# A change to a kernel

A Trainium2 kernel in Tile for eight cores. Each change is traced through the code before it is run; then its result is given, and at the end why.

## The inputs

From the reference program:

~~~python
kernel_name = 'mk_xattn_ffn_d1_seqx_r8_9e84fe'
~~~

The reference program's inputs, by name, type and shape, before any split over the cores:

~~~text
x: bfloat16 [4, 256, 256]
ctx_1024: bfloat16 [4, 256, 128]
L0_xattn_Wq: bfloat16 [256, 2048]
L0_xattn_Wk: bfloat16 [128, 2048]
L0_xattn_Wv: bfloat16 [128, 2048]
L0_xattn_Wo: bfloat16 [2048, 256]
L0_xattn_gq: bfloat16 [128]
L0_xattn_gk: bfloat16 [128]
L0_ffn_W_fc: bfloat16 [1024, 256]
L0_ffn_W_proj: bfloat16 [256, 1024]
~~~

## The kernel

This version passes the check below.

~~~python
import numpy as np
import concourse.bass as bass
import concourse.tile as tile
from concourse import mybir
from concourse.libnrt import (
    PhysicalAddress,
    get_dma_mask_from_physical,
    logical_to_physical_core_id,
)
F32 = mybir.dt.float32
BF16 = mybir.dt.bfloat16
ACT = mybir.ActivationFunctionType
OP = mybir.AluOpType
AX = mybir.AxisListType
ALL = ("core_a", "core_b", "hbm")
BATCH = ("core_a", "core_b")
GROUP = [list(range(8))]
P = 128
HH = 8
def input_shard_spec():
    return {
        "x": (BATCH, None, None),
        "ctx_1024": (BATCH, None, None),
        "L0_xattn_Wq": (None, "hbm"),
        "L0_xattn_Wk": (None, "hbm"),
        "L0_xattn_Wv": (None, "hbm"),
        "L0_xattn_Wo": ("hbm", None),
        "L0_ffn_W_fc": (ALL, None),
        "L0_ffn_W_proj": (None, ALL),
    }
def _peer(arm, rank):
    lg = arm.logical - arm.logical % 8 + rank
    phys = logical_to_physical_core_id(lg, arm.node_id_4, trn_type="TRN2")
    pa = PhysicalAddress.from_phys(phys)
    return pa, get_dma_mask_from_physical(arm.pa.phys, phys)
def _inc_to_rank0(rank):
    return 0 if rank == 0 else 16 if rank < 4 else 8
def kernel(tc, ins, outs):
    nc = tc.nc
    x, ctx = ins["x"], ins["ctx_1024"]
    Wq, Wk, Wv, Wo = (ins["L0_xattn_" + k] for k in ("Wq", "Wk", "Wv", "Wo"))
    gq, gk = ins["L0_xattn_gq"], ins["L0_xattn_gk"]
    Wfc, Wproj = ins["L0_ffn_W_fc"], ins["L0_ffn_W_proj"]
    out = outs[0]
    from contextlib import ExitStack
    with ExitStack() as es:
        sb = es.enter_context(tc.sbuf_pool(name="sb", bufs=1))
        wk2 = es.enter_context(tc.sbuf_pool(name="wk2", bufs=2))
        big = es.enter_context(tc.psum_pool(name="big", bufs=2))
        sm = es.enter_context(tc.psum_pool(name="sm", bufs=3))
        x_sb = sb.tile([P, 2, 256], BF16, name="x_sb")
        c_sb = sb.tile([P, 2, 128], BF16, name="c_sb")
        wq_sb = sb.tile([P, 2, 1024], BF16, name="wq_sb")
        wk_sb = sb.tile([P, 1024], BF16, name="wk_sb")
        wv_sb = sb.tile([P, 1024], BF16, name="wv_sb")
        wo_sb = sb.tile([P, 8, 256], BF16, name="wo_sb")
        wf_sb = sb.tile([P, 512], BF16, name="wf_sb")
        g_sb = sb.tile([P, 2], BF16, name="g_sb")
        wg = sb.tile([P, 8, 512], BF16, name="wg")
        wmine = sb.tile([P, 512], BF16, name="wmine")
        recv = sb.tile([P, 256], BF16, name="recv")
        part = sb.tile([P, 256], BF16, name="part")
        gat = sb.tile([P, 8, 256], BF16, name="gat")
        yout = sb.tile([P, 256], BF16, name="yout")
        pid = nc.sync.partition_id()
        own = (pid % 2) * P
        nc.sync.dma_start(out=x_sb[:, 0, :], in_=x[0, bass.ds(P - own, P), :])
        nc.sync.dma_start(out=x_sb[:, 1, :], in_=x[0, bass.ds(own, P), :])
        nc.scalar.dma_start(out=c_sb[:], in_=ctx[0].rearrange("(c p) d -> p c d", p=P))
        nc.scalar.dma_start(out=wk_sb[:], in_=Wk[:, :])
        nc.gpsimd.dma_start(out=wf_sb[:, 0:256], in_=Wfc[:, :])
        nc.gpsimd.dma_start(
            out=wf_sb[:, 256:512].rearrange("p (t h) -> p t h", t=2),
            in_=Wproj.rearrange("(t p) h -> p t h", p=P),
        )
        nc.sync.dma_start(out=wq_sb[:], in_=Wq.rearrange("(c p) n -> p c n", p=P))
        nc.gpsimd.dma_start(out=g_sb[:, 0:1], in_=gq.rearrange("(p o) -> p o", o=1))
        nc.gpsimd.dma_start(out=g_sb[:, 1:2], in_=gk.rearrange("(p o) -> p o", o=1))
        nc.sync.dma_start(out=wv_sb[:], in_=Wv[:, :])
        nc.sync.dma_start(out=wo_sb[:], in_=Wo.rearrange("(h p) n -> p h n", p=P))
        ident = sb.tile([P, P], BF16, name="ident")
        ones = sb.tile([P, P], BF16, name="ones")
        selw = sb.tile([P, 240], BF16, name="selw")
        back = sb.tile([P, 8, P], BF16, name="back")
        eps5 = sb.tile([P, 1], F32, name="eps5")
        epsf = sb.tile([P, 1], F32, name="epsf")
        epsq = sb.tile([P, 1], F32, name="epsq")
        nc.vector.memset(ones[:], 1.0)
        nc.vector.memset(selw[:], 0.0)
        nc.vector.memset(selw[:, 112:128], 1.0)
        nc.vector.memset(eps5[:], 1e-5)
        nc.vector.memset(epsf[:], float(np.finfo(np.float32).eps))
        nc.vector.memset(epsq[:], 128 * 1e-5)
        nc.gpsimd.affine_select(
            out=ident[:], in_=ones[:], pattern=[[-1, P]], compare_op=OP.is_equal,
            fill=0.0, base=0, channel_multiplier=1,
        )
        nc.vector.memset(back[:], 1.0)
        nc.gpsimd.affine_select(
            out=back[:], in_=back[:], pattern=[[-16, 8], [0, P]], compare_op=OP.is_equal,
            fill=0.0, base=0, channel_multiplier=1,
        )
        v_sb = sb.tile([P, 2, 8, 129], BF16, name="v_sb")
        nc.gpsimd.memset(v_sb[:, :, :, 128:129], 1.0)
        nc.gpsimd.memset(gat[:], 0.0)
        cT = sb.tile([P, 256], BF16, name="cT")
        ps = sm.tile([P, 256], BF16, name="ps_c", tag="sm")
        for c in range(2):
            nc.tensor.transpose(ps[:, c * P:(c + 1) * P], c_sb[:, c, :], ident[:])
        nc.vector.tensor_copy(cT[:], ps[:])
        st = sb.tile([P, 2, 6], F32, name="st")
        mv = sb.tile([P, 2, 2], F32, name="mv")
        rs = sb.tile([P, 2], F32, name="rs")
        xn = sb.tile([P, 2, 256], BF16, name="xn")
        for t in range(2):
            nc.vector.bn_stats(st[:, t, :], x_sb[:, t, :])
            nc.vector.bn_aggr(mv[:, t, :], st[:, t, :])
        nc.scalar.activation(rs[:], mv[:, :, 1], ACT.Ln, bias=eps5[:])
        nc.scalar.activation(rs[:], rs[:], ACT.Exp, scale=-0.5)
        xT = sb.tile([P, 2, 256], BF16, name="xT")
        psx = sm.tile([P, 2, 256], BF16, name="ps_x", tag="sm")
        for t in range(2):
            nc.vector.tensor_scalar(
                xn[:, t, :], x_sb[:, t, :], mv[:, t, 0:1], rs[:, t:t + 1],
                OP.subtract, OP.mult,
            )
            for c in range(2):
                nc.tensor.transpose(
                    psx[:, c, t * P:(t + 1) * P], xn[:, t, c * P:(c + 1) * P], ident[:]
                )
        nc.vector.tensor_copy(xT[:], psx[:])
        gg = sb.tile([P, 1], F32, name="gg")
        nc.vector.tensor_tensor(gg[:], g_sb[:, 0:1], g_sb[:, 1:2], OP.mult)
        kT = sb.tile([P, 8, 256], BF16, name="kT")
        sqk = sb.tile([P, 8, 256], BF16, name="sqk")
        rk = sb.tile([P, 16], F32, name="rk")
        psk2 = sm.tile([P, 16], F32, name="psk2", tag="sm")
        for g in range(2):
            pk = big.tile([P, 4, 256], F32, name="pk", tag="big")
            for j in range(4):
                h = 4 * g + j
                nc.tensor.matmul(pk[:, j, :], wk_sb[:, h * P:(h + 1) * P], cT[:],
                                 start=True, stop=True)
            nc.scalar.activation(sqk[:, 4 * g:4 * g + 4, :], pk[:], ACT.Square)
            nc.vector.tensor_scalar(kT[:, 4 * g:4 * g + 4, :], pk[:], gg[:], None, OP.mult)
            for j in range(4):
                h = 4 * g + j
                for c in range(2):
                    i = 2 * h + c
                    nc.tensor.matmul(psk2[:, i:i + 1], sqk[:, h, c * P:(c + 1) * P],
                                     ones[:, 0:1], start=True, stop=True)
        nc.scalar.activation(rk[:], psk2[:], ACT.Ln, bias=eps5[:], scale=1.0 / 128)
        nc.scalar.activation(rk[:], rk[:], ACT.Exp, scale=-0.5)
        qraw = sb.tile([P, 8, 256], BF16, name="qraw")
        sqq = sb.tile([P, 8, 256], BF16, name="sqq")
        qT = sb.tile([P, 8, 256], BF16, name="qT")
        rq = sb.tile([P, 256], F32, name="rq")
        rqb = sb.tile([P, 256], BF16, name="rqb")
        psq2 = sm.tile([P, 256], F32, name="psq2", tag="sm")
        for g in range(2):
            pq = big.tile([P, 4, 256], F32, name="pq", tag="big")
            for j in range(4):
                h = 4 * g + j
                for c in range(2):
                    nc.tensor.matmul(pq[:, j, :], wq_sb[:, c, h * P:(h + 1) * P],
                                     xT[:, c, :], start=c == 0, stop=c == 1)
            gs = slice(4 * g, 4 * g + 4)
            nc.scalar.copy(qraw[:, gs, :], pq[:])
            nc.vector.tensor_tensor(sqq[:, gs, :], qraw[:, gs, :], qraw[:, gs, :], OP.mult)
            for j in range(4):
                h = 4 * g + j
                nc.tensor.matmul(psq2[:], selw[:, 112 - 16 * h:240 - 16 * h], sqq[:, h, :],
                                 start=h == 0, stop=h == 7)
        nc.scalar.activation(rq[:], psq2[:], ACT.Ln, bias=epsq[:])
        nc.scalar.activation(rqb[:], rq[:], ACT.Exp, scale=-0.5)
        for g in range(2):
            pb = big.tile([P, 4, 256], F32, name="pb", tag="big")
            gs = slice(4 * g, 4 * g + 4)
            for j in range(4):
                nc.tensor.matmul(pb[:, j, :], back[:, 4 * g + j, :], rqb[:],
                                 start=True, stop=True)
            nc.vector.tensor_tensor(qT[:, gs, :], pb[:], qraw[:, gs, :], OP.mult)
        for c in range(2):
            pv = big.tile([P, 8, 128], F32, name="pv", tag="big")
            for s in range(2):
                nc.tensor.matmul(pv[:, 4 * s:4 * s + 4, :], cT[:, c * P:(c + 1) * P],
                                 wv_sb[:, s * 512:(s + 1) * 512], start=True, stop=True)
            nc.vector.tensor_copy(v_sb[:, c, :, 0:128], pv[:])
        pT = sb.tile([P, 8, 2, 256], BF16, name="pT")
        for j in range(4):
            pS = big.tile([P, 2, 2, 256], F32, name="pS", tag="big")
            for i in range(2):
                h = 2 * j + i
                for c in range(2):
                    nc.tensor.matmul(pS[:, i, c, :], kT[:, h, c * P:(c + 1) * P], qT[:, h, :],
                                     start=True, stop=True)
                    nc.scalar.activation(pT[:, h, c, :], pS[:, i, c, :], ACT.Exp,
                                         scale=rk[:, 2 * h + c:2 * h + c + 1])
        w3 = wf_sb[:].rearrange("p (g e) -> p g e", e=64)
        sc = sb.tile([P, 8], F32, name="sc")
        scb = sb.tile([P, 8], BF16, name="scb")
        thr = sb.tile([P, 8], F32, name="thr")
        nthr = sb.tile([P, 8], F32, name="nthr")
        nc.vector.tensor_reduce(sc[:], w3, AX.X, OP.add, apply_absolute_value=True)
        nc.vector.tensor_scalar(scb[:], sc[:], 1.0 / 64, 1e-8, OP.mult, OP.max)
        nc.vector.tensor_scalar(thr[:], scb[:], 0.501953125, None, OP.mult)
        nc.vector.tensor_scalar(nthr[:], scb[:], -0.501953125, None, OP.mult)
        wp = sb.tile([P, 8, 64], BF16, name="wp")
        wn = sb.tile([P, 8, 64], BF16, name="wn")
        wt = sb.tile([P, 8, 64], BF16, name="wt")
        bc8 = [P, 8, 64]
        nc.vector.tensor_tensor(wp[:], w3, thr[:].unsqueeze(2).broadcast_to(bc8), OP.is_gt)
        nc.vector.tensor_tensor(wn[:], w3, nthr[:].unsqueeze(2).broadcast_to(bc8), OP.is_lt)
        nc.vector.tensor_tensor(wp[:], wp[:], wn[:], OP.subtract)
        nc.vector.tensor_tensor(wt[:], wp[:], scb[:].unsqueeze(2).broadcast_to(bc8), OP.mult)
        wtf = wt[:].rearrange("p g e -> p (g e)")
        psw = sm.tile([P, 512], BF16, name="psw", tag="sm")
        for i in range(4):
            nc.tensor.transpose(psw[:, i * P:(i + 1) * P], wtf[:, i * P:(i + 1) * P], ident[:])
        nc.vector.tensor_copy(wmine[:], psw[:])
        cc = es.enter_context(tc.collective(
            replica_groups=GROUP, shared_outs=[wg[:], recv[:], gat[:]], sems=3))
        inc = cc.remote_dma_broadcast_einops(
            wg[:], wmine[:], remote_sem=cc.sems[0], repeat="R p f -> S p R f")
        cc.wait_inc(cc.sems[0], inc, acquire=[wg[:]])
        on = sb.tile([P, 2, 8, P], BF16, name="on")
        oT = sb.tile([P, 2, 8, P], BF16, name="oT")
        rc = sb.tile([P, 2, 8], F32, name="rc")
        x2 = sb.tile([P, 256], F32, name="x2")
        for t in range(2):
            po = sm.tile([P, 256], F32, name="po", tag="po", bufs=1)
            for g in range(2):
                pa = big.tile([P, 4, 256], F32, name="pa", tag="big")
                gs = slice(4 * g, 4 * g + 4)
                for j in range(4):
                    h = 4 * g + j
                    for c in range(2):
                        nc.tensor.matmul(pa[:, j, 0:129], pT[:, h, c, t * P:(t + 1) * P],
                                         v_sb[:, c, h, :], start=c == 0, stop=c == 1)
                nc.vector.reciprocal(rc[:, t, gs], pa[:, :, 128])
                nc.vector.tensor_tensor(
                    on[:, t, gs, :], pa[:, :, 0:128],
                    rc[:, t, gs].unsqueeze(2).broadcast_to([P, 4, P]), OP.mult)
                pt = sm.tile([P, 4, P], BF16, name="pt", tag="sm")
                for j in range(4):
                    nc.tensor.transpose(pt[:, j, :], on[:, t, 4 * g + j, :], ident[:])
                nc.scalar.copy(oT[:, t, gs, :], pt[:])
                for j in range(4):
                    h = 4 * g + j
                    nc.tensor.matmul(po[:], oT[:, t, h, :], wo_sb[:, h, :],
                                     start=h == 0, stop=h == 7)
            if t == 0:
                nc.vector.tensor_copy(part[:], po[:])
                for arm in tc.SwitchCoreId([mybir.EngineType.Pool], n=256):
                    pa_, mask = _peer(arm, (arm.logical % 8) ^ 1)
                    cc.remote_dma(recv[:], part[:], remote_sem=cc.sems[1], pid=pa_.pnc,
                                  routing_id=pa_.rid, dma_engine_mask=mask)
                cc.wait_inc(cc.sems[1], 16, acquire=[recv[:]])
            else:
                nc.vector.tensor_tensor(x2[:], po[:], x_sb[:, 1, :], OP.add)
        nc.vector.tensor_tensor(x2[:], x2[:], recv[:], OP.add)
        st2 = sb.tile([P, 6], F32, name="st2")
        mv2 = sb.tile([P, 2], F32, name="mv2")
        rs2 = sb.tile([P, 1], F32, name="rs2")
        xn2 = sb.tile([P, 256], BF16, name="xn2")
        xT2 = sb.tile([P, 2, P], BF16, name="xT2")
        nc.vector.bn_stats(st2[:], x2[:])
        nc.vector.bn_aggr(mv2[:], st2[:])
        nc.scalar.activation(rs2[:], mv2[:, 1:2], ACT.Ln, bias=eps5[:])
        nc.scalar.activation(rs2[:], rs2[:], ACT.Exp, scale=-0.5)
        nc.vector.tensor_scalar(xn2[:], x2[:], mv2[:, 0:1], rs2[:], OP.subtract, OP.mult)
        psx2 = sm.tile([P, 2, P], BF16, name="psx2", tag="sm")
        for c in range(2):
            nc.tensor.transpose(psx2[:, c, :], xn2[:, c * P:(c + 1) * P], ident[:])
        nc.vector.tensor_copy(xT2[:], psx2[:])
        ph = big.tile([P, 8, P], F32, name="ph", tag="big")
        rl = sb.tile([P, 8, P], BF16, name="rl")
        h2 = sb.tile([P, 8, P], BF16, name="h2")
        h4 = sb.tile([P, 8, P], BF16, name="h4")
        py = sm.tile([P, 256], F32, name="py", tag="sm")
        pss = sm.tile([P, 1], F32, name="pss", tag="po", bufs=1)
        for g in range(2):
            gs = slice(4 * g, 4 * g + 4)
            for j in range(4):
                r = 4 * g + j
                for c in range(2):
                    nc.tensor.matmul(ph[:, r, :], wg[:, r, c * P:(c + 1) * P], xT2[:, c, :],
                                     start=c == 0, stop=c == 1)
            nc.scalar.activation(rl[:, gs, :], ph[:, gs, :], ACT.Relu)
            nc.vector.tensor_tensor(h2[:, gs, :], rl[:, gs, :], rl[:, gs, :], OP.mult)
            nc.vector.tensor_tensor(h4[:, gs, :], h2[:, gs, :], h2[:, gs, :], OP.mult)
        for r in range(8):
            nc.tensor.matmul(py[:], h2[:, r, :], wg[:, r, 256:512], start=r == 0, stop=r == 7)
        for r in range(8):
            nc.tensor.matmul(pss[:], h4[:, r, :], ones[:, 0:1], start=r == 0, stop=r == 7)
        rf = sb.tile([P, 1], F32, name="rf")
        nc.scalar.activation(rf[:], pss[:], ACT.Ln, bias=epsf[:], scale=1.0 / 1024)
        nc.scalar.activation(rf[:], rf[:], ACT.Exp, scale=-0.5)
        nc.vector.scalar_tensor_tensor(yout[:], py[:], rf[:], x2[:], OP.mult, OP.add)
        nc.vector.tensor_copy(gat[:, 0, :], yout[:])
        for arm in tc.SwitchCoreId([mybir.EngineType.Pool], n=256):
            rank = arm.logical % 8
            if rank == 0:
                cc.wait_inc(cc.sems[2], sum(map(_inc_to_rank0, range(8))), acquire=[gat[:]])
            else:
                pa_, mask = _peer(arm, 0)
                assert bin(mask).count("1") == _inc_to_rank0(rank)
                cc.remote_dma(gat[:, rank, :], yout[:], remote_sem=cc.sems[2], pid=pa_.pnc,
                              routing_id=pa_.rid, dma_engine_mask=mask)
        nc.sync.dma_start(
            out=out[:, :, :].flatten().rearrange("(r p d) -> p r d", p=P, d=256), in_=gat[:])
~~~

## The check

Each version is built for the chip and then run in the instruction-level simulator with its race detector on. The run must end, and the outputs must be finite and agree with the reference within bounds. A version can fail by a data race, a semaphore race, a deadlock, NaN or inf, wrong values, a read of memory that it has not written, or a refusal by the build. The simulator fills memory that was never written with NaN and refuses most reads of bytes that still belong to an earlier tile. Tile gives a tile its slot at its first write; tiles of one tag take their slots in the order in which the code first writes them, while other ready work may be reordered; a deadlock over slots is found when the kernel is built.

## Change 1, to the kernel above

~~~diff
--- before.py
+++ after.py
@@ -12,11 +12,11 @@
 ACT = mybir.ActivationFunctionType
 OP = mybir.AluOpType
 AX = mybir.AxisListType
+ET = mybir.EngineType
 ALL = ("core_a", "core_b", "hbm")
 BATCH = ("core_a", "core_b")
 GROUP = [list(range(8))]
 P = 128
-HH = 8
 def input_shard_spec():
     return {
         "x": (BATCH, None, None),
@@ -42,270 +42,335 @@
     gq, gk = ins["L0_xattn_gq"], ins["L0_xattn_gk"]
     Wfc, Wproj = ins["L0_ffn_W_fc"], ins["L0_ffn_W_proj"]
     out = outs[0]
+    V, S, T, G = nc.vector, nc.scalar, nc.tensor, nc.gpsimd
     from contextlib import ExitStack
     with ExitStack() as es:
         sb = es.enter_context(tc.sbuf_pool(name="sb", bufs=1))
-        wk2 = es.enter_context(tc.sbuf_pool(name="wk2", bufs=2))
-        big = es.enter_context(tc.psum_pool(name="big", bufs=2))
-        sm = es.enter_context(tc.psum_pool(name="sm", bufs=3))
-        x_sb = sb.tile([P, 2, 256], BF16, name="x_sb")
-        c_sb = sb.tile([P, 2, 128], BF16, name="c_sb")
-        wq_sb = sb.tile([P, 2, 1024], BF16, name="wq_sb")
-        wk_sb = sb.tile([P, 1024], BF16, name="wk_sb")
-        wv_sb = sb.tile([P, 1024], BF16, name="wv_sb")
-        wo_sb = sb.tile([P, 8, 256], BF16, name="wo_sb")
-        wf_sb = sb.tile([P, 512], BF16, name="wf_sb")
-        g_sb = sb.tile([P, 2], BF16, name="g_sb")
-        wg = sb.tile([P, 8, 512], BF16, name="wg")
-        wmine = sb.tile([P, 512], BF16, name="wmine")
-        recv = sb.tile([P, 256], BF16, name="recv")
-        part = sb.tile([P, 256], BF16, name="part")
-        gat = sb.tile([P, 8, 256], BF16, name="gat")
-        yout = sb.tile([P, 256], BF16, name="yout")
-        pid = nc.sync.partition_id()
-        own = (pid % 2) * P
-        nc.sync.dma_start(out=x_sb[:, 0, :], in_=x[0, bass.ds(P - own, P), :])
-        nc.sync.dma_start(out=x_sb[:, 1, :], in_=x[0, bass.ds(own, P), :])
-        nc.scalar.dma_start(out=c_sb[:], in_=ctx[0].rearrange("(c p) d -> p c d", p=P))
-        nc.scalar.dma_start(out=wk_sb[:], in_=Wk[:, :])
-        nc.gpsimd.dma_start(out=wf_sb[:, 0:256], in_=Wfc[:, :])
-        nc.gpsimd.dma_start(
-            out=wf_sb[:, 256:512].rearrange("p (t h) -> p t h", t=2),
-            in_=Wproj.rearrange("(t p) h -> p t h", p=P),
-        )
-        nc.sync.dma_start(out=wq_sb[:], in_=Wq.rearrange("(c p) n -> p c n", p=P))
-        nc.gpsimd.dma_start(out=g_sb[:, 0:1], in_=gq.rearrange("(p o) -> p o", o=1))
-        nc.gpsimd.dma_start(out=g_sb[:, 1:2], in_=gk.rearrange("(p o) -> p o", o=1))
+        pp = es.enter_context(tc.psum_pool(name="pp", bufs=8))
+        def bank(name, shape, dt=F32):
+            return pp.tile(shape, dt, name=name, tag="b")
+        def st(name, shape, dt=BF16):
+            return sb.tile(shape, dt, name=name)
+        x_sb = st("x_sb", [P, 2, 256])
+        c_sb = st("c_sb", [P, 2, 128])
+        wq_sb = st("wq_sb", [P, 2, 1024])
+        wk_sb = st("wk_sb", [P, 1024])
+        wv_sb = st("wv_sb", [P, 1024])
+        wo_sb = st("wo_sb", [P, 8, 256])
+        wf_sb = st("wf_sb", [P, 512])
+        g_sb = st("g_sb", [P, 2])
+        wg = st("wg", [P, 8, 512])
+        wmine = st("wmine", [P, 512])
+        recv = st("recv", [P, 256])
+        part = st("part", [P, 256])
+        gat = st("gat", [P, 8, 256])
+        es.enter_context(tc.manual_schedule(
+            engines={ET.PE, ET.Activation, ET.DVE, ET.Pool, ET.SP}))
+        nc.sync.dma_start(out=x_sb[:], in_=x[0].rearrange("(t p) d -> p t d", p=P))
+        S.dma_start(out=c_sb[:], in_=ctx[0].rearrange("(c p) d -> p c d", p=P))
+        S.dma_start(out=wk_sb[:], in_=Wk[:, :])
+        wqv = Wq.rearrange("(c p) n -> p c n", p=P)
+        for g in range(2):
+            nc.sync.dma_start(out=wq_sb[:, :, g * 512:(g + 1) * 512],
+                              in_=wqv[:, :, g * 512:(g + 1) * 512])
+        S.preload_act_table_set("natural_log_exp_and_others")
+        ident = st("ident", [P, P])
+        ones = st("ones", [P, P])
+        selw = st("selw", [P, 240])
+        back = st("back", [P, 8, P])
+        epsk = st("epsk", [P, 1], F32)
+        epsq = st("epsq", [P, 1], F32)
+        G.memset(ones[:], 1.0)
+        G.affine_select(out=ident[:], in_=ones[:], pattern=[[-1, P]], compare_op=OP.is_equal,
+                        fill=0.0, base=0, channel_multiplier=1)
+        G.dma_start(out=g_sb[:, 0:1], in_=gq.rearrange("(p o) -> p o", o=1))
+        G.dma_start(out=g_sb[:, 1:2], in_=gk.rearrange("(p o) -> p o", o=1))
         nc.sync.dma_start(out=wv_sb[:], in_=Wv[:, :])
+        G.dma_start(out=wf_sb[:, 0:256], in_=Wfc[:, :])
+        G.dma_start(out=wf_sb[:, 256:512].rearrange("p (t h) -> p t h", t=2),
+                    in_=Wproj.rearrange("(t p) h -> p t h", p=P))
         nc.sync.dma_start(out=wo_sb[:], in_=Wo.rearrange("(h p) n -> p h n", p=P))
-        ident = sb.tile([P, P], BF16, name="ident")
-        ones = sb.tile([P, P], BF16, name="ones")
-        selw = sb.tile([P, 240], BF16, name="selw")
-        back = sb.tile([P, 8, P], BF16, name="back")
-        eps5 = sb.tile([P, 1], F32, name="eps5")
-        epsf = sb.tile([P, 1], F32, name="epsf")
-        epsq = sb.tile([P, 1], F32, name="epsq")
-        nc.vector.memset(ones[:], 1.0)
-        nc.vector.memset(selw[:], 0.0)
-        nc.vector.memset(selw[:, 112:128], 1.0)
-        nc.vector.memset(eps5[:], 1e-5)
-        nc.vector.memset(epsf[:], float(np.finfo(np.float32).eps))
-        nc.vector.memset(epsq[:], 128 * 1e-5)
-        nc.gpsimd.affine_select(
-            out=ident[:], in_=ones[:], pattern=[[-1, P]], compare_op=OP.is_equal,
-            fill=0.0, base=0, channel_multiplier=1,
-        )
-        nc.vector.memset(back[:], 1.0)
-        nc.gpsimd.affine_select(
-            out=back[:], in_=back[:], pattern=[[-16, 8], [0, P]], compare_op=OP.is_equal,
-            fill=0.0, base=0, channel_multiplier=1,
-        )
-        v_sb = sb.tile([P, 2, 8, 129], BF16, name="v_sb")
-        nc.gpsimd.memset(v_sb[:, :, :, 128:129], 1.0)
-        nc.gpsimd.memset(gat[:], 0.0)
-        cT = sb.tile([P, 256], BF16, name="cT")
-        ps = sm.tile([P, 256], BF16, name="ps_c", tag="sm")
+        G.affine_select(out=back[:], in_=ones[:].unsqueeze(1).broadcast_to([P, 8, P]),
+                        pattern=[[-16, 8], [0, P]], compare_op=OP.is_equal,
+                        fill=0.0, base=0, channel_multiplier=1)
+        v_sb = st("v_sb", [P, 2, 8, 129])
+        G.memset(v_sb[:, :, :, 128:129], 1.0)
+        V.memset(selw[:], 0.0)
+        V.memset(selw[:, 112:128], 1.0)
+        V.memset(epsk[:], 1e-5)
+        V.memset(epsq[:], 65536.0 * 128 * 1e-10)
+        half = nc.vector.partition_id() % 2
+        cT = st("cT", [P, 256])
+        ps = bank("ps_c", [P, 256], BF16)
         for c in range(2):
-            nc.tensor.transpose(ps[:, c * P:(c + 1) * P], c_sb[:, c, :], ident[:])
-        nc.vector.tensor_copy(cT[:], ps[:])
-        st = sb.tile([P, 2, 6], F32, name="st")
-        mv = sb.tile([P, 2, 2], F32, name="mv")
-        rs = sb.tile([P, 2], F32, name="rs")
-        xn = sb.tile([P, 2, 256], BF16, name="xn")
+            T.transpose(ps[:, c * P:(c + 1) * P], c_sb[:, c, :], ident[:])
+        V.tensor_copy(cT[:], ps[:])
+        xsum = st("xsum", [P, 2], F32)
+        xj = st("xj", [P, 2, 256])
+        xn = st("xn", [P, 2, 256])
         for t in range(2):
-            nc.vector.bn_stats(st[:, t, :], x_sb[:, t, :])
-            nc.vector.bn_aggr(mv[:, t, :], st[:, t, :])
-        nc.scalar.activation(rs[:], mv[:, :, 1], ACT.Ln, bias=eps5[:])
-        nc.scalar.activation(rs[:], rs[:], ACT.Exp, scale=-0.5)
-        xT = sb.tile([P, 2, 256], BF16, name="xT")
-        psx = sm.tile([P, 2, 256], BF16, name="ps_x", tag="sm")
+            S.activation(xj[:, t, :], x_sb[:, t, :], ACT.Copy, accum_out=xsum[:, t:t + 1])
         for t in range(2):
-            nc.vector.tensor_scalar(
-                xn[:, t, :], x_sb[:, t, :], mv[:, t, 0:1], rs[:, t:t + 1],
-                OP.subtract, OP.mult,
-            )
+            slot = 1 - half if t == 0 else half
+            V.tensor_scalar(xn[:, bass.ds(slot, 1), :], x_sb[:, t:t + 1, :], 256.0, xsum[:, t:t + 1],
+                            OP.mult, OP.subtract)
+        xT = st("xT", [P, 2, 2, P])
+        sqx = st("sqx", [P, 2, 2, P])
+        def x_transpose(t):
+            psx = bank("psx", [P, 2, P], BF16)
             for c in range(2):
-                nc.tensor.transpose(
-                    psx[:, c, t * P:(t + 1) * P], xn[:, t, c * P:(c + 1) * P], ident[:]
-                )
-        nc.vector.tensor_copy(xT[:], psx[:])
-        gg = sb.tile([P, 1], F32, name="gg")
-        nc.vector.tensor_tensor(gg[:], g_sb[:, 0:1], g_sb[:, 1:2], OP.mult)
-        kT = sb.tile([P, 8, 256], BF16, name="kT")
-        sqk = sb.tile([P, 8, 256], BF16, name="sqk")
-        rk = sb.tile([P, 16], F32, name="rk")
-        psk2 = sm.tile([P, 16], F32, name="psk2", tag="sm")
-        for g in range(2):
-            pk = big.tile([P, 4, 256], F32, name="pk", tag="big")
-            for j in range(4):
-                h = 4 * g + j
-                nc.tensor.matmul(pk[:, j, :], wk_sb[:, h * P:(h + 1) * P], cT[:],
-                                 start=True, stop=True)
-            nc.scalar.activation(sqk[:, 4 * g:4 * g + 4, :], pk[:], ACT.Square)
-            nc.vector.tensor_scalar(kT[:, 4 * g:4 * g + 4, :], pk[:], gg[:], None, OP.mult)
+                T.transpose(psx[:, c, :], xn[:, t, c * P:(c + 1) * P], ident[:])
+            V.tensor_copy(xT[:, t], psx[:])
+            V.scalar_tensor_tensor(sqx[:, t], xT[:, t], 0.5e-5, xT[:, t], OP.mult, OP.mult)
+        kraw = st("kraw", [P, 8, 256])
+        sqk = st("sqk", [P, 8, 256])
+        kT = st("kT", [P, 8, 256])
+        qraw = st("qraw", [P, 2, 8, P])
+        sqq = st("sqq", [P, 2, 8, P])
+        qT = st("qT", [P, 2, 8, P])
+        def k_mm(j):
+            pk = bank("pk", [P, 2, 256])
+            for i in range(2):
+                h = 2 * j + i
+                T.matmul(pk[:, i, :], wk_sb[:, h * P:(h + 1) * P], cT[:], start=True, stop=True)
+            hs = slice(2 * j, 2 * j + 2)
+            S.copy(kraw[:, hs, :], pk[:])
+            V.tensor_tensor(sqk[:, hs, :], kraw[:, hs, :], kraw[:, hs, :], OP.mult)
+        def q_mm(t, g):
+            pq = bank("pq", [P, 4, P])
             for j in range(4):
                 h = 4 * g + j
                 for c in range(2):
-                    i = 2 * h + c
-                    nc.tensor.matmul(psk2[:, i:i + 1], sqk[:, h, c * P:(c + 1) * P],
-                                     ones[:, 0:1], start=True, stop=True)
-        nc.scalar.activation(rk[:], psk2[:], ACT.Ln, bias=eps5[:], scale=1.0 / 128)
-        nc.scalar.activation(rk[:], rk[:], ACT.Exp, scale=-0.5)
-        qraw = sb.tile([P, 8, 256], BF16, name="qraw")
-        sqq = sb.tile([P, 8, 256], BF16, name="sqq")
-        qT = sb.tile([P, 8, 256], BF16, name="qT")
-        rq = sb.tile([P, 256], F32, name="rq")
-        rqb = sb.tile([P, 256], BF16, name="rqb")
-        psq2 = sm.tile([P, 256], F32, name="psq2", tag="sm")
-        for g in range(2):
-            pq = big.tile([P, 4, 256], F32, name="pq", tag="big")
-            for j in range(4):
-                h = 4 * g + j
-                for c in range(2):
-                    nc.tensor.matmul(pq[:, j, :], wq_sb[:, c, h * P:(h + 1) * P],
-                                     xT[:, c, :], start=c == 0, stop=c == 1)
+                    T.matmul(pq[:, j, :], wq_sb[:, c, h * P:(h + 1) * P], xT[:, t, c, :],
+                             start=c == 0, stop=c == 1)
             gs = slice(4 * g, 4 * g + 4)
-            nc.scalar.copy(qraw[:, gs, :], pq[:])
-            nc.vector.tensor_tensor(sqq[:, gs, :], qraw[:, gs, :], qraw[:, gs, :], OP.mult)
-            for j in range(4):
-                h = 4 * g + j
-                nc.tensor.matmul(psq2[:], selw[:, 112 - 16 * h:240 - 16 * h], sqq[:, h, :],
-                                 start=h == 0, stop=h == 7)
-        nc.scalar.activation(rq[:], psq2[:], ACT.Ln, bias=epsq[:])
-        nc.scalar.activation(rqb[:], rq[:], ACT.Exp, scale=-0.5)
-        for g in range(2):
-            pb = big.tile([P, 4, 256], F32, name="pb", tag="big")
+            S.copy(qraw[:, t, gs, :], pq[:])
+            V.tensor_tensor(sqq[:, t, gs, :], qraw[:, t, gs, :], qraw[:, t, gs, :], OP.mult)
+        def sel(h):
+            return selw[:, 112 - 16 * h:240 - 16 * h]
+        x_transpose(0)
+        for j in range(4):
+            k_mm(j)
+        gg = st("gg", [P, 1], F32)
+        V.tensor_tensor(gg[:], g_sb[:, 0:1], g_sb[:, 1:2], OP.mult)
+        psk2 = bank("psk2", [P, 256])
+        for h in range(8):
+            T.matmul(psk2[:], sel(h), sqk[:, h, :], start=h == 0, stop=h == 7)
+        rk = st("rk", [P, 256], F32)
+        rkb = st("rkb", [P, 256])
+        S.activation(rk[:], psk2[:], ACT.Ln, bias=epsk[:], scale=1.0 / 128)
+        S.activation(rkb[:], rk[:], ACT.Exp, scale=-0.5)
+        rq = st("rq", [P, 2, P], F32)
+        rqb = st("rqb", [P, 2, P])
+        def q_norm(t):
+            psq2 = bank("psq2", [P, P])
+            for c in range(2):
+                T.matmul(psq2[:], ones[:], sqx[:, t, c, :], start=c == 0, stop=False)
+            for h in range(8):
+                T.matmul(psq2[:], sel(h), sqq[:, t, h, :], start=False, stop=h == 7)
+            S.activation(rq[:, t], psq2[:], ACT.Ln, bias=epsq[:])
+            S.activation(rqb[:, t], rq[:, t], ACT.Exp, scale=-0.5)
+        def k_scale(j):
+            pb = bank("pbk", [P, 2, 256])
+            for i in range(2):
+                T.matmul(pb[:, i, :], back[:, 2 * j + i, :], rkb[:], start=True, stop=True)
+            hs = slice(2 * j, 2 * j + 2)
+            V.scalar_tensor_tensor(kT[:, hs, :], pb[:], gg[:], kraw[:, hs, :], OP.mult, OP.mult)
+        def q_scale(t, g):
+            pb = bank("pbq", [P, 4, P])
             gs = slice(4 * g, 4 * g + 4)
             for j in range(4):
-                nc.tensor.matmul(pb[:, j, :], back[:, 4 * g + j, :], rqb[:],
-                                 start=True, stop=True)
-            nc.vector.tensor_tensor(qT[:, gs, :], pb[:], qraw[:, gs, :], OP.mult)
-        for c in range(2):
-            pv = big.tile([P, 8, 128], F32, name="pv", tag="big")
-            for s in range(2):
-                nc.tensor.matmul(pv[:, 4 * s:4 * s + 4, :], cT[:, c * P:(c + 1) * P],
-                                 wv_sb[:, s * 512:(s + 1) * 512], start=True, stop=True)
-            nc.vector.tensor_copy(v_sb[:, c, :, 0:128], pv[:])
-        pT = sb.tile([P, 8, 2, 256], BF16, name="pT")
-        for j in range(4):
-            pS = big.tile([P, 2, 2, 256], F32, name="pS", tag="big")
+                T.matmul(pb[:, j, :], back[:, 4 * g + j, :], rqb[:, t], start=True, stop=True)
+            V.tensor_tensor(qT[:, t, gs, :], pb[:], qraw[:, t, gs, :], OP.mult)
+        def v_mm(c, s):
+            pv = bank("pv", [P, 4, P])
+            T.matmul(pv[:], cT[:, c * P:(c + 1) * P], wv_sb[:, s * 512:(s + 1) * 512],
+                     start=True, stop=True)
+            S.copy(v_sb[:, c, 4 * s:4 * s + 4, 0:128], pv[:])
+        pT = st("pT", [P, 2, 8, 2, P])
+        def scores(t, j):
+            pS = bank("pS", [P, 2, 2, P])
             for i in range(2):
                 h = 2 * j + i
                 for c in range(2):
-                    nc.tensor.matmul(pS[:, i, c, :], kT[:, h, c * P:(c + 1) * P], qT[:, h, :],
-                                     start=True, stop=True)
-                    nc.scalar.activation(pT[:, h, c, :], pS[:, i, c, :], ACT.Exp,
-                                         scale=rk[:, 2 * h + c:2 * h + c + 1])
+                    T.matmul(pS[:, i, c, :], kT[:, h, c * P:(c + 1) * P], qT[:, t, h, :],
+                             start=True, stop=True)
+            S.activation(pT[:, t, 2 * j:2 * j + 2], pS[:], ACT.Exp)
+        q_mm(0, 0)
+        q_mm(0, 1)
+        k_scale(0)
+        q_norm(0)
+        k_scale(1)
+        q_scale(0, 0)
+        k_scale(2)
+        q_scale(0, 1)
+        k_scale(3)
+        x_transpose(1)
+        v_mm(0, 0)
+        v_mm(1, 0)
+        scores(0, 0)
+        scores(0, 1)
+        q_mm(1, 0)
+        q_mm(1, 1)
+        v_mm(0, 1)
+        v_mm(1, 1)
+        scores(0, 2)
+        scores(0, 3)
+        q_norm(1)
         w3 = wf_sb[:].rearrange("p (g e) -> p g e", e=64)
-        sc = sb.tile([P, 8], F32, name="sc")
-        scb = sb.tile([P, 8], BF16, name="scb")
-        thr = sb.tile([P, 8], F32, name="thr")
-        nthr = sb.tile([P, 8], F32, name="nthr")
-        nc.vector.tensor_reduce(sc[:], w3, AX.X, OP.add, apply_absolute_value=True)
-        nc.vector.tensor_scalar(scb[:], sc[:], 1.0 / 64, 1e-8, OP.mult, OP.max)
-        nc.vector.tensor_scalar(thr[:], scb[:], 0.501953125, None, OP.mult)
-        nc.vector.tensor_scalar(nthr[:], scb[:], -0.501953125, None, OP.mult)
-        wp = sb.tile([P, 8, 64], BF16, name="wp")
-        wn = sb.tile([P, 8, 64], BF16, name="wn")
-        wt = sb.tile([P, 8, 64], BF16, name="wt")
+        sc = st("sc", [P, 8], F32)
+        scb = st("scb", [P, 8])
+        thr = st("thr", [P, 8], F32)
+        nthr = st("nthr", [P, 8], F32)
+        V.tensor_reduce(sc[:], w3, AX.X, OP.add, apply_absolute_value=True)
+        G.tensor_scalar(scb[:], sc[:], 1.0 / 64, 1e-8, OP.mult, OP.max)
+        G.tensor_scalar(thr[:], scb[:], 0.501953125, None, OP.mult)
+        G.tensor_scalar(nthr[:], scb[:], -0.501953125, None, OP.mult)
+        wp = st("wp", [P, 8, 64])
+        wn = st("wn", [P, 8, 64])
+        wt = st("wt", [P, 8, 64])
         bc8 = [P, 8, 64]
-        nc.vector.tensor_tensor(wp[:], w3, thr[:].unsqueeze(2).broadcast_to(bc8), OP.is_gt)
-        nc.vector.tensor_tensor(wn[:], w3, nthr[:].unsqueeze(2).broadcast_to(bc8), OP.is_lt)
-        nc.vector.tensor_tensor(wp[:], wp[:], wn[:], OP.subtract)
-        nc.vector.tensor_tensor(wt[:], wp[:], scb[:].unsqueeze(2).broadcast_to(bc8), OP.mult)
+        G.tensor_tensor(wp[:], w3, thr[:].unsqueeze(2).broadcast_to(bc8), OP.is_gt)
+        G.tensor_tensor(wn[:], w3, nthr[:].unsqueeze(2).broadcast_to(bc8), OP.is_lt)
+        G.tensor_tensor(wp[:], wp[:], wn[:], OP.subtract)
+        G.tensor_tensor(wt[:], wp[:], scb[:].unsqueeze(2).broadcast_to(bc8), OP.mult)
+        G.memset(gat[:], 0.0)
         wtf = wt[:].rearrange("p g e -> p (g e)")
-        psw = sm.tile([P, 512], BF16, name="psw", tag="sm")
+        psw = bank("psw", [P, 512], BF16)
         for i in range(4):
-            nc.tensor.transpose(psw[:, i * P:(i + 1) * P], wtf[:, i * P:(i + 1) * P], ident[:])
-        nc.vector.tensor_copy(wmine[:], psw[:])
+            T.transpose(psw[:, i * P:(i + 1) * P], wtf[:, i * P:(i + 1) * P], ident[:])
+        V.tensor_copy(wmine[:], psw[:])
         cc = es.enter_context(tc.collective(
             replica_groups=GROUP, shared_outs=[wg[:], recv[:], gat[:]], sems=3))
         inc = cc.remote_dma_broadcast_einops(
             wg[:], wmine[:], remote_sem=cc.sems[0], repeat="R p f -> S p R f")
+        on = st("on", [P, 2, 8, P])
+        oT = st("oT", [P, 2, 8, P])
+        rc = st("rc", [P, 2, 8], F32)
+        HG = [(0, 3), (3, 6), (6, 8)]
+        def av(t, k):
+            a, b = HG[k]
+            n = b - a
+            pa = bank("pa", [P, n, 129])
+            for h in range(a, b):
+                for c in range(2):
+                    T.matmul(pa[:, h - a, :], pT[:, t, h, c, :], v_sb[:, c, h, :],
+                             start=c == 0, stop=c == 1)
+            V.reciprocal(rc[:, t, a:b], pa[:, :, 128])
+            V.tensor_tensor(on[:, t, a:b, :], pa[:, :, 0:128],
+                            rc[:, t, a:b].unsqueeze(2).broadcast_to([P, n, P]), OP.mult)
+        def o_tr(t, k):
+            a, b = HG[k]
+            n = b - a
+            pt = bank("pt", [P, n, P], BF16)
+            for h in range(a, b):
+                T.transpose(pt[:, h - a, :], on[:, t, h, :], ident[:])
+            V.tensor_copy(oT[:, t, a:b, :], pt[:])
+        def wo(t, po, k):
+            a, b = HG[k]
+            for h in range(a, b):
+                T.matmul(po[:], oT[:, t, h, :], wo_sb[:, h, :], start=h == 0, stop=h == 7)
+        po0 = bank("po0", [P, 256])
+        av(0, 0)
+        q_scale(1, 0)
+        av(0, 1)
+        q_scale(1, 1)
+        av(0, 2)
+        o_tr(0, 0)
+        scores(1, 0)
+        o_tr(0, 1)
+        scores(1, 1)
+        o_tr(0, 2)
+        wo(0, po0, 0)
+        scores(1, 2)
+        wo(0, po0, 1)
+        wo(0, po0, 2)
+        scores(1, 3)
+        V.tensor_copy(part[:], po0[:])
+        for arm in tc.SwitchCoreId([ET.Pool], n=256):
+            pa_, mask = _peer(arm, (arm.logical % 8) ^ 1)
+            cc.remote_dma(recv[:], part[:], remote_sem=cc.sems[1], pid=pa_.pnc,
+                          routing_id=pa_.rid, dma_engine_mask=mask)
+        cc.wait_inc(cc.sems[1], 16, acquire=[recv[:]])
+        po1 = bank("po1", [P, 256])
+        av(1, 0)
+        av(1, 1)
+        o_tr(1, 0)
+        av(1, 2)
+        wo(1, po1, 0)
+        o_tr(1, 1)
+        wo(1, po1, 1)
+        o_tr(1, 2)
+        wo(1, po1, 2)
+        xr = st("xr", [P, 1, 256], F32)
+        V.tensor_tensor(xr[:], x_sb[:, bass.ds(half, 1), :], recv[:].unsqueeze(1), OP.add)
+        x2 = st("x2", [P, 256], F32)
+        x2s = st("x2s", [P, 1], F32)
+        V.tensor_tensor_reduce(x2[:], po1[:], xr[:, 0, :], 1.0, 0.0, OP.add, OP.add, x2s[:])
+        xn2 = st("xn2", [P, 256])
+        xT2 = st("xT2", [P, 2, P])
+        V.tensor_scalar(xn2[:], x2[:], 256.0, x2s[:], OP.mult, OP.subtract)
+        psx2 = bank("psx2", [P, 2, P], BF16)
+        for c in range(2):
+            T.transpose(psx2[:, c, :], xn2[:, c * P:(c + 1) * P], ident[:])
+        V.tensor_copy(xT2[:], psx2[:])
         cc.wait_inc(cc.sems[0], inc, acquire=[wg[:]])
-        on = sb.tile([P, 2, 8, P], BF16, name="on")
-        oT = sb.tile([P, 2, 8, P], BF16, name="oT")
-        rc = sb.tile([P, 2, 8], F32, name="rc")
-        x2 = sb.tile([P, 256], F32, name="x2")
-        for t in range(2):
-            po = sm.tile([P, 256], F32, name="po", tag="po", bufs=1)
-            for g in range(2):
-                pa = big.tile([P, 4, 256], F32, name="pa", tag="big")
-                gs = slice(4 * g, 4 * g + 4)
-                for j in range(4):
-                    h = 4 * g + j
-                    for c in range(2):
-                        nc.tensor.matmul(pa[:, j, 0:129], pT[:, h, c, t * P:(t + 1) * P],
-                                         v_sb[:, c, h, :], start=c == 0, stop=c == 1)
-                nc.vector.reciprocal(rc[:, t, gs], pa[:, :, 128])
-                nc.vector.tensor_tensor(
-                    on[:, t, gs, :], pa[:, :, 0:128],
-                    rc[:, t, gs].unsqueeze(2).broadcast_to([P, 4, P]), OP.mult)
-                pt = sm.tile([P, 4, P], BF16, name="pt", tag="sm")
-                for j in range(4):
-                    nc.tensor.transpose(pt[:, j, :], on[:, t, 4 * g + j, :], ident[:])
-                nc.scalar.copy(oT[:, t, gs, :], pt[:])
-                for j in range(4):
-                    h = 4 * g + j
-                    nc.tensor.matmul(po[:], oT[:, t, h, :], wo_sb[:, h, :],
-                                     start=h == 0, stop=h == 7)
-            if t == 0:
-                nc.vector.tensor_copy(part[:], po[:])
-                for arm in tc.SwitchCoreId([mybir.EngineType.Pool], n=256):
-                    pa_, mask = _peer(arm, (arm.logical % 8) ^ 1)
-                    cc.remote_dma(recv[:], part[:], remote_sem=cc.sems[1], pid=pa_.pnc,
-                                  routing_id=pa_.rid, dma_engine_mask=mask)
-                cc.wait_inc(cc.sems[1], 16, acquire=[recv[:]])
-            else:
-                nc.vector.tensor_tensor(x2[:], po[:], x_sb[:, 1, :], OP.add)
-        nc.vector.tensor_tensor(x2[:], x2[:], recv[:], OP.add)
-        st2 = sb.tile([P, 6], F32, name="st2")
-        mv2 = sb.tile([P, 2], F32, name="mv2")
-        rs2 = sb.tile([P, 1], F32, name="rs2")
-        xn2 = sb.tile([P, 256], BF16, name="xn2")
-        xT2 = sb.tile([P, 2, P], BF16, name="xT2")
-        nc.vector.bn_stats(st2[:], x2[:])
-        nc.vector.bn_aggr(mv2[:], st2[:])
-        nc.scalar.activation(rs2[:], mv2[:, 1:2], ACT.Ln, bias=eps5[:])
-        nc.scalar.activation(rs2[:], rs2[:], ACT.Exp, scale=-0.5)
-        nc.vector.tensor_scalar(xn2[:], x2[:], mv2[:, 0:1], rs2[:], OP.subtract, OP.mult)
-        psx2 = sm.tile([P, 2, P], BF16, name="psx2", tag="sm")
-        for c in range(2):
-            nc.tensor.transpose(psx2[:, c, :], xn2[:, c * P:(c + 1) * P], ident[:])
-        nc.vector.tensor_copy(xT2[:], psx2[:])
-        ph = big.tile([P, 8, P], F32, name="ph", tag="big")
-        rl = sb.tile([P, 8, P], BF16, name="rl")
-        h2 = sb.tile([P, 8, P], BF16, name="h2")
-        h4 = sb.tile([P, 8, P], BF16, name="h4")
-        py = sm.tile([P, 256], F32, name="py", tag="sm")
-        pss = sm.tile([P, 1], F32, name="pss", tag="po", bufs=1)
-        for g in range(2):
-            gs = slice(4 * g, 4 * g + 4)
-            for j in range(4):
-                r = 4 * g + j
+        st2 = st("st2", [P, 6], F32)
+        mv2 = st("mv2", [P, 2], F32)
+        be = st("be", [P, 1], F32)
+        rl = st("rl", [P, 8, P])
+        h2 = st("h2", [P, 8, P])
+        ph = [None] * 4
+        def f1(k):
+            ph[k] = bank("ph", [P, 2, P])
+            for i in range(2):
                 for c in range(2):
-                    nc.tensor.matmul(ph[:, r, :], wg[:, r, c * P:(c + 1) * P], xT2[:, c, :],
-                                     start=c == 0, stop=c == 1)
-            nc.scalar.activation(rl[:, gs, :], ph[:, gs, :], ACT.Relu)
-            nc.vector.tensor_tensor(h2[:, gs, :], rl[:, gs, :], rl[:, gs, :], OP.mult)
-            nc.vector.tensor_tensor(h4[:, gs, :], h2[:, gs, :], h2[:, gs, :], OP.mult)
-        for r in range(8):
-            nc.tensor.matmul(py[:], h2[:, r, :], wg[:, r, 256:512], start=r == 0, stop=r == 7)
-        for r in range(8):
-            nc.tensor.matmul(pss[:], h4[:, r, :], ones[:, 0:1], start=r == 0, stop=r == 7)
-        rf = sb.tile([P, 1], F32, name="rf")
-        nc.scalar.activation(rf[:], pss[:], ACT.Ln, bias=epsf[:], scale=1.0 / 1024)
-        nc.scalar.activation(rf[:], rf[:], ACT.Exp, scale=-0.5)
-        nc.vector.scalar_tensor_tensor(yout[:], py[:], rf[:], x2[:], OP.mult, OP.add)
-        nc.vector.tensor_copy(gat[:, 0, :], yout[:])
-        for arm in tc.SwitchCoreId([mybir.EngineType.Pool], n=256):
+                    T.matmul(ph[k][:, i, :], wg[:, 2 * k + i, c * P:(c + 1) * P], xT2[:, c, :],
+                             start=c == 0, stop=c == 1)
+            ks = slice(2 * k, 2 * k + 2)
+            S.activation(rl[:, ks, :], ph[k][:], ACT.Relu, scale=1.0 / 256)
+            V.tensor_tensor(h2[:, ks, :], rl[:, ks, :], rl[:, ks, :], OP.mult)
+        py = bank("py", [P, 256])
+        pg = bank("pg", [P, P])
+        def f2(k):
+            for r in (2 * k, 2 * k + 1):
+                T.matmul(py[:], h2[:, r, :], wg[:, r, 256:512], start=r == 0, stop=r == 7)
+        def gram(k):
+            for r in (2 * k, 2 * k + 1):
+                T.matmul(pg[:], h2[:, r, :], h2[:, r, :], start=r == 0, stop=r == 7)
+        f1(0)
+        V.bn_stats(st2[:], x2[:])
+        V.bn_aggr(mv2[:], st2[:])
+        V.tensor_scalar(be[:], mv2[:, 1:2], 1e-5, None, OP.add)
+        V.scalar_tensor_tensor(be[:], be[:], float(np.finfo(np.float32).eps), be[:],
+                               OP.mult, OP.mult)
+        f1(1)
+        gram(0)
+        f1(2)
+        gram(1)
+        f1(3)
+        f2(0)
+        gram(2)
+        f2(1)
+        gram(3)
+        f2(2)
+        f2(3)
+        dg = st("dg", [P, P], F32)
+        ss = st("ss", [P, 1], F32)
+        rf = st("rf", [P, 1], F32)
+        V.tensor_tensor_reduce(dg[:], pg[:], ident[:], 1.0, 0.0, OP.mult, OP.add, ss[:])
+        S.activation(rf[:], ss[:], ACT.Ln, bias=be[:], scale=1.0 / 1024)
+        S.activation(rf[:], rf[:], ACT.Exp, scale=-0.5)
+        V.scalar_tensor_tensor(gat[:, 0, :], py[:], rf[:], x2[:], OP.mult, OP.add)
+        for arm in tc.SwitchCoreId([ET.Pool], n=256):
             rank = arm.logical % 8
             if rank == 0:
                 cc.wait_inc(cc.sems[2], sum(map(_inc_to_rank0, range(8))), acquire=[gat[:]])
             else:
                 pa_, mask = _peer(arm, 0)
                 assert bin(mask).count("1") == _inc_to_rank0(rank)
-                cc.remote_dma(gat[:, rank, :], yout[:], remote_sem=cc.sems[2], pid=pa_.pnc,
+                cc.remote_dma(gat[:, rank, :], gat[:, 0, :], remote_sem=cc.sems[2], pid=pa_.pnc,
                               routing_id=pa_.rid, dma_engine_mask=mask)
-        nc.sync.dma_start(
-            out=out[:, :, :].flatten().rearrange("(r p d) -> p r d", p=P, d=256), in_=gat[:])
+        ov = out[:, :, :].flatten().rearrange("(r p d) -> p r d", p=P, d=256)
+        nc.sync.dma_start(out=ov[:, 0:4, :], in_=gat[:, 0:4, :])
+        S.dma_start(out=ov[:, 4:8, :], in_=gat[:, 4:8, :])
~~~

### Trace

1. The diff, in order.
 - Header: adds `ET`, drops `HH`, which nothing reads.
 - Pools: `big`/`sm` become one PSUM pool `pp`, `bufs=8`, tag `"b"`. `tc.manual_schedule` covers five engines.
 - Loads: `x_sb` in natural order, `wq_sb` in two DMAs, activation table preload.
 - Constants: memsets partly move to Pool, and `epsq` changes.
 - x: an ACT row sum, `xn` at run-time slot `half`, and `sqx`.
 - K, Q: `kraw`, `rkb`, `kT` scaled before scores, split by token tile `t`.
 - Ternary weights: most steps move to Pool.
 - Attention: heads go in groups `HG`, and `po0`/`po1` are separate.
 - FFN: the layer norm factor is folded into `be`, and `gram` replaces `h4`.
 - Tail: `gat[:, 0, :]` becomes the send source, and the output splits into two DMAs.

2. Bank sizes, against 2048 bytes. `pk` [2,256] fp32 is 2048, `pq`, `pv`, `pbq` [4,128] are 2048, `pS` [2,2,128] is 2048. `pa` with n=3 is 3*129*4 = 1548. `psw` is 512 bf16 = 1024. `po0`, `py` are 1024, `pg` 512. Eight slots of one bank make exactly 16 KiB per partition, the whole of PSUM.

3. Can eight slots deadlock in fixed program order? `ps_c`, `psx`, each `pk` and each `pq` have their readers written straight after their matmuls. Around `wo(0, po0, 0)`, `po0` is live across `scores(1, 2)`, whose `pS` is drained inside the call: two live. At the end the first writes run ph0, ph1, `pg` (in `gram(0)`), ph2, ph3, `py`. Each `ph` is read by the Relu inside `f1`, so in written order two are live at most. A slot wait therefore always rests on earlier instructions.

4. Accumulation groups. The Trainium skill (PSUM) states that `first_mm` clears the bits of the whole bank in the written quadrants. In `pa`, head h finishes c=0,1 before the next head starts, so cleared bits harm nothing already summed. `psq2` begins with `start=c == 0` on `ones`, then continues with `start=False` through h=7: ten matmuls in one group over all 128 partitions. `py` and `pg` interleave but hold separate banks.

5. Is the half order right? Before, slot 0 held the other half and slot 1 the own one. Now `slot = 1 - half if t == 0 else half`. For half=0, t=0 goes to 1 and t=1 to 0; for half=1, t=0 goes to 0 and t=1 to 1. The own half lands in slot 1 both times, and both slots are written before `x_transpose(0)` reads. Later `x_sb[:, bass.ds(half, 1), :]` reads natural order, so it picks the own rows. Shapes [P,1,256] agree on both sides.

6. Q scaling. `xn` is 256x - sum = 256(x-mean), so its squared row sum is 65536*256*var. Times 0.5e-5 that is 65536*128*1e-5*var. `epsq` is 65536*128*1e-10. Together they give 65536*128*1e-5*(var+1e-5), which is the old eps carried through the dropped factor, with 1/sqrt(128) folded in. `qraw` carries 256 and the root carries 256, so they cancel.

7. K scaling. `sel(h)` at h=0 has ones in columns 0..15, at h=3 in 48..63, at h=7 in 112..127. `back` selects row 16h, so `pbk` broadcasts 1/sqrt(mean+1e-5). `kT` is that times `gg` times `kraw`, and the Exp drops its `rk` scale accordingly. The operand `pb` is the only PSUM input of the instruction, within the one-PSUM-input rule.

8. Order of use under the fixed schedule. `scores(0, 0)` needs `kT` heads 0,1 from `k_scale(0)` and `qT` from `q_scale(0, 0)`, both earlier. `scores(0, 3)` needs heads 6,7: `k_scale(3)`, `q_scale(0, 1)`, earlier. `av(0, 0)` needs heads 0..2 of `v_sb`, written by `v_mm(0, 0)` and `v_mm(1, 0)`. `scores(1, 2)` needs `q_scale(1, 1)`, called between `av(0, 1)` and `av(0, 2)`. `av(1, 2)` needs `scores(1, 3)`, earlier. No first read precedes its writer.

9. Pool's new work. `G.tensor_scalar` and `G.tensor_tensor` touch `sc`, `scb`, `w3`, `wp`, all in SBUF; none touches PSUM, which Pool cannot reach. Each partition's chain stays on the same Q7 core. `psw` is drained by `V.tensor_copy`. The first reader, `T.transpose` of `wtf`, follows `wt`.

10. FFN algebra. `xn2` is 256(x2-mean), and Relu with `scale=1.0 / 256` restores it. The squared hidden then lacks rs², so the normaliser is mean(h2²)+eps/rs⁴. `be` is (var+1e-5), then be*eps*be = eps*(var+1e-5)². `pg` diagonal entry m is the sum over features of h2[f,m]², and `dg` masks it with `ident`, so `ss` is the per-token sum. All these accumulators are fp32. The argument order of `tensor_tensor_reduce` is unseen; read as scale, start value, op0, op1, sum it gives `x2 = po1 + xr`.

11. Could cores wait on one another in a ring? Each core's order is: broadcast from `wmine`, send of `part`, wait `sems[1]` for 16, wait `sems[0]` for `inc`, then rank 0 waits on `sems[2]` and the others send. Nothing waited for comes after that wait on its sender. The wait on `sems[0]` moved later, but still precedes `f1(0)`, the first `wg` read.

12. Tail: does sending from `gat[:, 0, :]` clash with incoming writes? Ranks 1..7 write rank 0's `gat[:, 1..7, :]`, disjoint from its column 0. Ranks 1..7 receive nothing in `gat`, and column 0 has no later writer. `G.memset(gat[:], 0.0)` precedes `tc.collective`, as required for remote arrivals. Both output DMAs read after `acquire=[gat[:]]`, and the first also after Vector's write of column 0; their ranges 0:4 and 4:8 cover all eight.

13. Remaining legality. Transposes keep bf16 in and out. `S.activation(..., ACT.Copy, accum_out=xsum...)` sums to fp32. The preloaded set has exp and ln together; the Trainium skill (ScalarE) says copy and relu are filler in every set. All Vector operands start at partition 0, so the two-quadrant hang cannot arise.

14. Weighing: no race, cycle, unwritten read or algebra slip is found. The riskiest new access is the run-time slot write of `xn`, closed by `slot = 1 - half if t == 0 else half`, which fills both slots. Some doubt stays with unseen builder calls (`preload_act_table_set`, `tensor_tensor_reduce`, Pool's compare ops). The forecast is that the version passes; a build refusal would be the next likeliest outcome.

Verdict before the run: it passes the check (chance of passing: 80 in 100).

### Result

The version was refused by the build.

~~~text
AssertionError: tensor_tensor on nc.gpsimd: is_gt with in0 dt.bfloat16, in1 dt.float32 and out dt.bfloat16 has no Pool-engine datapath: with a floating-point out the Pool engine runs only pow, or add, subtract and mult on floating-point inputs (neuron-cc: NCC_IBIR766 "the Pool engine only supports pow/add/subtract/mult for float TensorTensor", or NCC_IXCG966 / NCC_IXCG083 when in0 is a 32- or 64-bit integer); use nc.vector.tensor_tensor
~~~

## Trying a fix

The build names a `tensor_tensor` on `nc.gpsimd` with `is_gt`, `in0` bfloat16, `in1` float32 and `out` bfloat16. That is `G.tensor_tensor(wp[:], w3, thr...)`: `w3` is a view of `wf_sb`, bf16 by the default of `st`, `thr` is F32 and `wp` is bf16. By the message, a floating-point output on Pool leaves only pow, add, subtract and mult, so the comparison has no datapath there. The change set this off by moving the ternary chain from `nc.vector` to `G`. The next line has the same slip with `nthr` and `OP.is_lt`. Both comparisons have to run on an engine that supports them. The message names Vector, where the kernel that passed ran these same operands. The following subtract and mult have floating-point inputs and are in the allowed list, so they stay on Pool, as does the rest of the moved work.

~~~diff
--- before.py
+++ after.py
@@ -231,6 +231,6 @@
         wt = st("wt", [P, 8, 64])
         bc8 = [P, 8, 64]
-        G.tensor_tensor(wp[:], w3, thr[:].unsqueeze(2).broadcast_to(bc8), OP.is_gt)
-        G.tensor_tensor(wn[:], w3, nthr[:].unsqueeze(2).broadcast_to(bc8), OP.is_lt)
+        V.tensor_tensor(wp[:], w3, thr[:].unsqueeze(2).broadcast_to(bc8), OP.is_gt)
+        V.tensor_tensor(wn[:], w3, nthr[:].unsqueeze(2).broadcast_to(bc8), OP.is_lt)
         G.tensor_tensor(wp[:], wp[:], wn[:], OP.subtract)
         G.tensor_tensor(wt[:], wp[:], scb[:].unsqueeze(2).broadcast_to(bc8), OP.mult)
~~~

Both comparisons return to Vector, so no Pool comparison is left among the `tensor_tensor` calls. The new handoffs run Vector `sc`, Pool `thr` and `nthr`, Vector `wp` and `wn`, then Pool again. Each waits only on an earlier line, so no cycle forms. The risk is a second refusal that the first one hid, most likely at `tensor_tensor_reduce`, a run-time slice or the scheduled collective. That leaves a moderate chance of passing. Chance of passing: 66 in 100.

The patched version passed the check.

The run confirms that the two comparisons were the fault, and it showed none of the further refusals that the forecast feared; the patched version was not run on a chip. The patch cures the fault for the check. It gives up part of the move to Pool: the chain now crosses to Vector after `nthr` and back before the subtract. The build stopped at `OP.is_gt` and the hunk moved both comparisons together, so no run shows `OP.is_lt` refused alone; the rule that the message prints covers it, since `is_lt` also writes a bfloat16 output and is not among the operations it allows.

## Why change 1 failed

The deciding rule comes from the build's message: an elementwise operation on two tensors needs a datapath on the engine that is to run it, and Pool has none for a comparison that writes a floating-point result. Before the change both comparisons were `nc.vector.tensor_tensor` calls, and the choice of the Vector engine protected them.

On a chip. The build refuses this version, so no program exists and nothing reaches a chip.

The trace in hindsight. Step 9 went wrong. It checked that the moved operands lie in SBUF ("none touches PSUM, which Pool cannot reach") and that each partition stays on one core. It never asked whether Pool has each operation, though the diff prints `OP.is_gt` and `OP.is_lt` on `G.tensor_tensor`. Memory reach was taken for legality. Step 14 did name "Pool's compare ops" as unseen doubt, but tested nothing and left 80 on a pass. The change of `nc.vector` to `G` on those two lines was the visible sign; the patched version takes back just that.

Step 11 is also inaccurate. It lists the waits on `sems[1]` and `sems[0]` as instructions that a core passes in turn. Here `cc.wait_inc` only declares a count, and the later accesses of `recv`, `wg` or `gat` wait. Its conclusion that no ring forms is not harmed.

To carry over. When elementwise work moves from the Vector engine to Pool, check each operation together with its instruction form and dtypes. With a floating-point out, a `tensor_tensor` on Pool may be only pow, or add, subtract or mult on floating-point inputs; a comparison is refused, and so is any other operation outside that list.
